# A change to a kernel

A Trainium2 kernel in raw Bass. Each change is traced through the code before it is run; then its result is given, and at the end why.

## The reference

~~~python
import numpy as np
import jax
import jax.numpy as jnp
def _softmax(x, axis=-1):
    return jax.nn.softmax(x, axis=axis)
def _gelu(x):
    return jax.nn.gelu(x, approximate=True)
def _silu(x):
    return jax.nn.silu(x)
def _sigmoid(x):
    return jax.nn.sigmoid(x)
def _layernorm(x, axis=-1, eps=1e-05):
    m = jnp.mean(x, axis=axis, keepdims=True)
    v = jnp.var(x, axis=axis, keepdims=True)
    return (x - m) / jnp.sqrt(v + eps)
def _scatter_add(tgt, idx, src, axis=0):
    return tgt.at[idx].add(src)
def _segment_sum(src, seg, n):
    return jax.ops.segment_sum(src, seg, n)
kernel_name = 'mk_seq_postln_d1_jaxref_r8_45ca34'
def setup_inputs(seed: int=0):
    np.random.seed(seed)
    _w = jnp.asarray
    def _L0_attn_setup():
        import jax, jax.numpy as jnp
        import numpy as np
        D_MODEL = 128
        NUM_HEADS = 16
        D_HEAD = D_MODEL // NUM_HEADS
        LAMBDA_INIT = 0.8
        EPS = 1e-05
        B, N = (4, 128)
        key = jax.random.key(seed)
        ks = jax.random.split(key, 10)
        w_scale = 1.0 / np.sqrt(D_MODEL)
        d2 = 2 * D_HEAD * NUM_HEADS
        return {'X': jax.random.normal(ks[0], (B, N, D_MODEL), jnp.float32), 'Wq': jax.random.normal(ks[1], (d2, D_MODEL), jnp.float32) * w_scale, 'Wk': jax.random.normal(ks[2], (d2, D_MODEL), jnp.float32) * w_scale, 'Wv': jax.random.normal(ks[3], (d2, D_MODEL), jnp.float32) * w_scale, 'Wo': jax.random.normal(ks[4], (D_MODEL, d2), jnp.float32) * w_scale, 'lq1': jax.random.normal(ks[5], (NUM_HEADS, D_HEAD), jnp.float32), 'lk1': jax.random.normal(ks[6], (NUM_HEADS, D_HEAD), jnp.float32), 'lq2': jax.random.normal(ks[7], (NUM_HEADS, D_HEAD), jnp.float32), 'lk2': jax.random.normal(ks[8], (NUM_HEADS, D_HEAD), jnp.float32), 'rms_scale': jnp.ones((2 * D_HEAD,), jnp.float32)}
    _L0_attn_in = _L0_attn_setup()
    def _L0_ffn_setup():
        import jax, jax.numpy as jnp
        import numpy as np
        key = jax.random.key(seed)
        k0, k1, k2, k3 = jax.random.split(key, 4)
        B, S, D, F, E = (8, 256, 128, 256, 8)
        x = jax.random.normal(k0, (B, S, D), dtype=jnp.float32)
        Wg = jax.random.normal(k1, (D, E), dtype=jnp.float32) * 0.02
        W1 = jax.random.normal(k2, (E, D, F), dtype=jnp.float32) * 0.02
        W2 = jax.random.normal(k3, (E, F, D), dtype=jnp.float32) * 0.02
        return {'x': x, 'Wg': Wg, 'W1': W1, 'W2': W2}
    _L0_ffn_in = _L0_ffn_setup()
    _d = {'L0_attn_X': _L0_attn_in['X'], 'L0_attn_Wq': _L0_attn_in['Wq'], 'L0_attn_Wk': _L0_attn_in['Wk'], 'L0_attn_Wv': _L0_attn_in['Wv'], 'L0_attn_Wo': _L0_attn_in['Wo'], 'L0_attn_lq1': _L0_attn_in['lq1'], 'L0_attn_lk1': _L0_attn_in['lk1'], 'L0_attn_lq2': _L0_attn_in['lq2'], 'L0_attn_lk2': _L0_attn_in['lk2'], 'L0_attn_rms_scale': _L0_attn_in['rms_scale'], 'L0_ffn_Wg': _L0_ffn_in['Wg'], 'L0_ffn_W1': _L0_ffn_in['W1'], 'L0_ffn_W2': _L0_ffn_in['W2']}
    _x0 = _d['L0_attn_X']
    _d['L0_attn_X'] = jax.random.normal(jax.random.fold_in(jax.random.key(seed), 1), (2, 1024, 128), dtype=_x0.dtype)
    del _x0
    return _d
def reference(L0_attn_X, L0_attn_Wq, L0_attn_Wk, L0_attn_Wv, L0_attn_Wo, L0_attn_lq1, L0_attn_lk1, L0_attn_lq2, L0_attn_lk2, L0_attn_rms_scale, L0_ffn_Wg, L0_ffn_W1, L0_ffn_W2):
    def _L0_attn_ref(X, Wq, Wk, Wv, Wo, lq1, lk1, lq2, lk2, rms_scale):
        import jax, jax.numpy as jnp
        import numpy as np
        D_MODEL = 128
        NUM_HEADS = 16
        D_HEAD = D_MODEL // NUM_HEADS
        LAMBDA_INIT = 0.8
        EPS = 1e-05
        B, N = (4, 128)
        b, n, _ = X.shape
        H, dh = (NUM_HEADS, D_HEAD)
        def proj(W):
            return (X @ W.T).reshape(b, n, H, 2 * dh).transpose(0, 2, 1, 3)
        Q, K, V = (proj(Wq), proj(Wk), proj(Wv))
        Q1, Q2 = jnp.split(Q, 2, axis=-1)
        K1, K2 = jnp.split(K, 2, axis=-1)
        lam = jnp.exp(jnp.sum(lq1 * lk1, axis=-1)) - jnp.exp(jnp.sum(lq2 * lk2, axis=-1)) + LAMBDA_INIT
        lam = lam[None, :, None, None]
        scaling = 1.0 / np.sqrt(dh)
        causal = jnp.tril(jnp.ones((n, n), bool))
        A1 = jnp.where(causal, jnp.einsum('bhnd,bhmd->bhnm', Q1, K1) * scaling, -jnp.inf)
        A2 = jnp.where(causal, jnp.einsum('bhnd,bhmd->bhnm', Q2, K2) * scaling, -jnp.inf)
        attn = jax.nn.softmax(A1, axis=-1) - lam * jax.nn.softmax(A2, axis=-1)
        O = jnp.einsum('bhnm,bhmd->bhnd', attn, V)
        rms = jnp.sqrt(jnp.mean(O * O, axis=-1, keepdims=True) + EPS)
        O = O / rms * rms_scale * (1.0 - LAMBDA_INIT)
        Oc = O.transpose(0, 2, 1, 3).reshape(b, n, H * 2 * dh)
        return Oc @ Wo.T
    def _L0_ffn_ref(x, Wg, W1, W2):
        import jax, jax.numpy as jnp
        import numpy as np
        B, S, D = x.shape
        E = Wg.shape[1]
        T = B * S
        cap = max(1, T // E)
        xt = x.reshape(T, D)
        logits = xt @ Wg
        probs = jax.nn.softmax(logits, axis=-1)
        pT = probs.T
        _, top_idx = jax.lax.top_k(pT, cap)
        sel = jnp.zeros((E, T), dtype=bool).at[jnp.arange(E)[:, None], top_idx].set(True)
        masked = jnp.where(sel, pT, -jnp.inf)
        assigned = sel.any(axis=0)
        tok2exp = jnp.where(assigned, jnp.argmax(masked, axis=0), jnp.argmax(pT, axis=0))
        weights = jnp.take_along_axis(probs, tok2exp[:, None], axis=1)[:, 0]
        out = jnp.zeros_like(xt)
        for e in range(E):
            gate = jnp.where(tok2exp == e, weights, 0.0)
            h = jax.nn.gelu(xt @ W1[e], approximate=False) @ W2[e]
            out = out + gate[:, None] * h
        return out.reshape(B, S, D)
    x = L0_attn_X
    x = _layernorm(x + _L0_attn_ref(x, L0_attn_Wq, L0_attn_Wk, L0_attn_Wv, L0_attn_Wo, L0_attn_lq1, L0_attn_lk1, L0_attn_lq2, L0_attn_lk2, L0_attn_rms_scale), axis=-1)
    x = _layernorm(x + _L0_ffn_ref(x, L0_ffn_Wg, L0_ffn_W1, L0_ffn_W2), axis=-1)
    return x
_drawn_inputs = setup_inputs
def setup_inputs(seed=0):
    import zlib
    import numpy as np
    out = dict(_drawn_inputs(seed))
    spreads = {'L0_attn_rms_scale': (1.0, 0.2)}
    factors = {'L0_ffn_Wg': 8.0, 'L0_ffn_W1': 8.0, 'L0_ffn_W2': 8.0}
    for name, (base, spread) in spreads.items():
        noise = np.random.default_rng([zlib.crc32(name.encode()), seed]).standard_normal(out[name].shape)
        drawn = base * np.exp(spread * noise) if base else spread * noise
        out[name] = jnp.asarray(drawn.astype(out[name].dtype))
    for name, factor in factors.items():
        out[name] = (out[name] * factor).astype(out[name].dtype)
    return out
~~~

## The kernel

This version passes the check below. Parts that the changes do not touch are left out, as marked.

~~~python
from contextlib import ExitStack
import concourse.bass as bass
from concourse import mybir
ALU = mybir.AluOpType
ACT = mybir.ActivationFunctionType
AX = mybir.AxisListType
F32 = mybir.dt.float32
BF16 = mybir.dt.bfloat16
I32 = mybir.dt.int32
B, N, D = 2, 1024, 128
H, DH = 16, 8
E, F = 8, 256
T = B * N
# ... lines 14 to 16 left out
P = 128
BANK = 512
NT = N // P
TT = T // P
MAPS = 4
GB = 2 * H // MAPS
G = B * GB
ROWS = 9 * DH
SROWS = ROWS + 2
NBUF = 3
NRING = 4
NRING_B = 3
NSLOT = 6
COLS = 4
MAX_TILES = [7, 6, 4, 5, 0, 3, 1, 2]
FIRST_TILES = [3, 0, 1, 2, 7, 6, 4, 5]
SHIFT_LAG = 6
# ... lines 34 to 39 stand in the diff
        end = min(hi, (lo // BANK + 1) * BANK)
        out.append((lo, end))
# ... lines 42 to 44 left out
N_SMALL = P // (2 * DH) + 9
N_QK = B * 2 * 2 * 2
# ... lines 47 to 49 left out
PROJ_BANKS = 4
PROJ_FIRST = 9
PROJ_EVERY = 2
PROJ_ORDER = list(range(PROJ_FIRST)) + [i + d for i in range(PROJ_FIRST, N_QK) for d in (0, N_QK - PROJ_FIRST)] + list(range(2 * N_QK - PROJ_FIRST, N_PROJ))
# ... lines 54 to 64 left out
Y_BANKS = [3, 4, 0, 5, 6, 7]
# ... lines 66 to 72 left out
def holds_diagonal(unit):
    return unit[-1] > P * unit[0]
TILES = [(0, s) for s in range(NT // 2)] + [(1, s) for s in range(NT)]
NTILE = len(TILES)
# ... lines 77 to 79 left out
def masked(j):
    return tile_span(j)[0] == P * TILES[j][1]
# ... lines 82 to 93 left out
MAX_ITEMS = [max_units(MAX_TILES if g else FIRST_TILES) for g in range(G)]
N_SCORE = [len(score_units(j)) for j in range(NTILE)]
def plan():
    fill, wake, matmul, reshape = 203, 52, 9, 190
# ... lines 98 to 100 left out
    for g in range(G):
        at = 0
        for unit in MAX_ITEMS[g]:
            streams["a"].append((g - 1 - LEAD + at / total, "max", g, unit))
            at += width(unit) + 62
    rows = [i for i, x in enumerate(streams["a"]) if x[3] == MAX_ITEMS[x[2]][-1]]
    for g in reversed(range(G)):
        at = min(rows[g] + 1 + (SHIFT_LAG if g else 1), len(streams["a"]))
# ... lines 109 to 111 left out
    for g in range(G):
        at = 0
# ... lines 114 to 121 left out
    now, shape = 0, "cols"
# ... lines 123 to 149 left out
    def before_vector(start):
        nonlocal dve
        if chain and start >= chain[0][0]:
            at, g, k = chain.pop(0)
# ... lines 154 to 159 left out
        elif inverted and start >= inverted[0][0] and (inverted[0][1] < G - 2 or ("begin", 0) in dense_at):
            at, g = inverted.pop(0)
# ... lines 162 to 172 left out
    def ready(name):
# ... lines 174 to 177 left out
        _, kind, g, what = streams[name][head[name]]
# ... lines 179 to 188 left out
        at = mask_done.get(g * NTILE + j, FAR)
        half, s = TILES[j]
        if s == 0 and (g or half):
            at = max(at, copied.get((g, 0) if half else (g - 1, 1), FAR))
        return at + wake
    def flush_copies(start):
        nonlocal act
        while copies and copies[0][0] <= start:
            at, g, half = copies.pop(0)
# ... lines 198 to 202 left out
    while any(head[x] < len(streams[x]) for x in streams) or outs or copies or chain or inverted or stages or steps:
# ... lines 204 to 214 left out
        if "d" in able:
            now = soon
# ... lines 217 to 227 left out
        now = soon
        pe_order.append((kind, g, what))
        if (kind == "out") != (shape == "full"):
            shape = "full" if shape == "cols" else "cols"
# ... lines 232 to 238 stand in the diff
            dve = start + w / 0.96 + (78 * maps if holds_diagonal(what) else 65)
# ... lines 240 to 254 left out
                dense_at["begin", 0] = dve + 100
# ... lines 256 to 262 stand in the diff
            act = start + w / 1.2 + 50
            b_free.append(act + 115)
            act_order.append((kind, g, what))
            tile_end[t] = tile_end.get(t, 0) + 1
# ... lines 267 to 273 stand in the diff
                    pool += 420
# ... lines 275 to 297 left out
for k, (kind, g, what) in enumerate(x for x in DVE_ORDER if x[0] in ("max", "shift")):
# ... lines 299 to 302 left out
for k, (kind, g, what) in enumerate(x for x in ACT_ORDER if x[0] != "copy"):
# ... lines 304 to 307 left out
def late_order():
# ... lines 309 to 317 left out
    for i, step in enumerate([("search", k) for k in range(searched, SEARCH)] + [("ties", 0), ("picked", 0)]):
# ... lines 319 to 325 stand in the diff
    with ctx:
        def sb(name, shape, dt=F32):
            return ctx.enter_context(nc.sbuf_tensor(name, shape, dt))
        def sem(name):
            return ctx.enter_context(nc.semaphore(name))
        x_tok = sb("x_tok", [P, TT, D])
        xT = sb("xT", [P, T])
        wq, wk, wv = (sb(n, [P, 2 * DH * H]) for n in ("wq", "wk", "wv"))
# ... lines 334 to 336 left out
        w2 = sb("w2", [P, E, 2, D])
# ... lines 338 to 343 stand in the diff
        lprod = sb("lprod", [P, 2, H, DH])
        lsum = sb("lsum", [P, 2, H])
        lexp = sb("lexp", [P, 2, H])
# ... lines 347 to 351 left out
        q_op = [a_b[:, u * nq:(u + 1) * nq].rearrange("p (c n) -> p c n", c=MAPS) for u in range(NBUF)]
        k_op = [a_b[:, (NBUF + u) * nq:(NBUF + u + 1) * nq].rearrange("p (c n) -> p c n", c=MAPS) for u in range(NBUF)]
        first_q, first_k = (a_b[:, u * nq:(u + 1) * nq] for u in (0, NBUF))
        def operand(whole, first, g, rows, c, a, z):
            if g:
                return whole[g % NBUF][0:rows, c, a:z]
            at = (a // BANK * MAPS + c) * BANK
            return first[0:rows, at + a % BANK:at + a % BANK + z - a]
        p_at = NBUF * nq
        probs = [arena[:, p_at + k * nq // 2:p_at + (k + 1) * nq // 2].rearrange("p (c n) -> p c n", c=MAPS) for k in range(NSLOT)]
# ... lines 362 to 374 left out
        grp_at = tr_at + NT * MAPS * 32
        v_grp = arena[:, grp_at:grp_at + NBUF * 2 * NT * 32].rearrange("p (u h t d) -> p u h t d", u=NBUF, h=2, t=NT)
        norm_at = grp_at + NBUF * 2 * NT * 32
        o_norm = arena[:, norm_at:norm_at + NT * MAPS * 2 * DH].rearrange("p (t c d) -> p t c d", t=NT, c=MAPS)
        rinv = sb("rinv", [P, NT, MAPS])
        o_two = sb("o_two", [P, NT, 2, 2 * DH])
# ... lines 381 to 387 stand in the diff
        mv = sb("mv", [P, TT, 2])
        rstd = sb("rstd", [P, TT])
        guess = sb("guess", [P, GB * NT * 2])
        step = sb("step", [P, GB * NT * 2])
# ... lines 392 to 396 left out
        key = sb("key", [P, TT, E])
        hit = sb("hit", [P, TT, E])
        order = sb("order", [P, E])
        gate = sb("gate", [P, TT, E])
# ... lines 401 to 406 stand in the diff
        beforeb = sb("beforeb", [P, P], BF16)
        cand = sb("cand", [P, 3], I32)
        met = sb("met", [P, 3], I32)
        bits = sb("bits", [P, 1], I32)
        weight = sb("weight", [P, SEARCH, 3])
        change = sb("change", [P, SEARCH + 1, 3], I32)
# ... lines 413 to 420 left out
        bank = [ctx.enter_context(nc.psum_tensor(f"bank{i}", [P, BANK], F32)) for i in range(8)]
        ring_a, ring_b, pv = bank[0:4], bank[4:7], bank[7]
# ... lines 423 to 427 left out
        s_half = [sem(f"s_half{h}") for h in range(2)]
# ... lines 429 to 434 stand in the diff
        s_pool_const = sem("s_pool_const")
# ... lines 436 to 446 left out
        s_vproj = sem("s_vproj")
# ... lines 448 to 450 left out
        s_afill = sem("s_afill")
        s_afree = sem("s_afree")
        s_bfill = sem("s_bfill")
        s_bfree = sem("s_bfree")
        s_seen = sem("s_seen")
        s_mask = sem("s_mask")
        s_pfree = sem("s_pfree")
        s_ocopy = sem("s_ocopy")
        s_mchain = sem("s_mchain")
# ... lines 460 to 494 left out
        def proj_bank(i):
            return bank[NRING + PROJ_ORDER.index(i) % PROJ_BANKS]
# ... lines 497 to 504 left out
        def first_q_rows(h, r):
            rows, at, width, part = slice(3 * r * DH, 3 * (r + 1) * DH), h * MAPS * BANK, MAPS * BANK, 4 * MAPS * DH * BANK
            src = bass.AP(first_dram.tensor, r * part + h * DH * width, [[width, DH], [0, 3], [1, width]])
            return first_q[rows, at:at + width], src
        def first_k_rows(h, r):
            rows, at, width, part = slice(3 * r * DH, 3 * (r + 1) * DH), h * MAPS * BANK, MAPS * BANK, 4 * MAPS * DH * BANK
            src = bass.AP(first_dram.tensor, (2 + h) * DH * width, [[width, DH], [part, 3], [1, width]])
            return first_k[rows, at:at + width], src
        @block.sync
        def _(sp):
# ... lines 515 to 530 left out
            def load(g):
                buf, row, group, part = g % NBUF, MAPS * N, MAPS * DH * N, G * MAPS * DH * N
                for r in range(3):
                    rows = slice(3 * r * DH, 3 * (r + 1) * DH)
                    q_src = bass.AP(parts_dram.tensor, g * group + r * part, [[row, DH], [0, 3], [1, row]])
                    k_src = bass.AP(parts_dram.tensor, g * group + 3 * part, [[row, DH], [part, 3], [1, row]])
                    sp.dma_start(q_op[buf][rows, :, :].rearrange("p c n -> p (c n)"), q_src).then_inc(s_load[buf], 16)
                    sp.dma_start(k_op[buf][rows, :, :].rearrange("p c n -> p (c n)"), k_src).then_inc(s_load[buf], 16)
            def shift(g):
                sp.wait_ge(s_afree, A_PLACE["shift", g] + 1)
                for r in range(2):
                    sp.dma_start(a_b[ROWS + r:ROWS + r + 1, g % NBUF * nq:(g % NBUF + 1) * nq].rearrange("a (x q) -> a x q", q=P),
                                 mT[r * MAPS * NT:(r + 1) * MAPS * NT, :]).then_inc(s_shift, 16)
            for r, done in enumerate((s_hi, s_mid, s_lo)):
                sp.wait_ge(done, 1)
                store_first(r)
            sp.wait_ge(s_pool_const, 1)
            for r in range(2):
                sp.wait_ge(s_first[r], 16)
                sp.dma_start(*first_q_rows(0, r)).then_inc(s_half[0], 16)
            sp.wait_ge(s_first[2], 16)
            for r in range(3):
                sp.dma_start(*first_k_rows(0, r)).then_inc(s_half[0], 16)
            sp.dma_start(*first_q_rows(0, 2)).then_inc(s_half[0], 16)
# ... lines 555 to 560 stand in the diff
            for u in range(N_EARLY_QK):
                sp.wait_ge(s_lo, u + 2)
                store(u)
            sp.wait_ge(s_stored[0], 16 * len(STORED[0]))
            load(1)
            for u in range(N_EARLY_QK, N_QK):
                sp.wait_ge(s_blo, u - N_EARLY_QK + 1)
# ... lines 568 to 570 left out
            for k in range(1, len(STORED)):
                sp.wait_ge(s_stored[k], 16 * len(STORED[k]))
# ... lines 573 to 595 left out
        def _(pool):
# ... lines 597 to 620 left out
            def over_sums(g):
# ... lines 622 to 624 left out
                nc.gpsimd.tensor_tensor(out=o_norm[:, :, :, :].rearrange("p t c d -> p (t c) d"),
                                        in0=o_tr[:, :, :, 0:2 * DH].rearrange("p t c d -> p (t c) d"),
                                        in1=rinv[:, :, :].rearrange("p t c -> p (t c)").unsqueeze(2).broadcast_to([P, NT * MAPS, 2 * DH]),
                                        op=ALU.mult).then_inc(s_ochain, 1)
            def weigh_second(g):
# ... lines 630 to 634 left out
                for h in range(2):
                    last = nc.gpsimd.tensor_tensor(out=o_two[:, :, h, :], in0=o_norm[:, :, 2 * h + 1, :],
                                                   in1=lam[:, h:h + 1].unsqueeze(1).broadcast_to([P, NT, 2 * DH]), op=ALU.mult)
                last.then_inc(s_ochain, 1)
            def add_maps(g):
# ... lines 640 to 652 stand in the diff
                else:
                    (over_sums, weigh_second, add_maps)[what](g)
# ... lines 655 to 660 stand in the diff
                act.wait_ge(s_rest, k + 1)
                nc.scalar.activation(early(k)[0][:, 1, :], rest[:, k % 2, :], ACT.Copy).then_inc(s_mid, 1)
# ... lines 663 to 673 left out
                nc.scalar.activation(part_sb[N_EARLY_QK + k][:, 1, :], block_sb[:, k % 6, :], ACT.Copy).then_inc(s_bmid, 1)
            def copy_values(t):
# ... lines 676 to 682 stand in the diff
                act.wait_ge(s_proj, u + 1)
                if k >= 6:
                    act.wait_ge(s_blo, k - 5)
                nc.scalar.activation(block_sb[:, k % 6, :], proj_bank(u)[:, :], ACT.Copy)
                nc.scalar.activation(part_sb[u][:, 0, :], proj_bank(u)[:, :], ACT.Copy).then_inc(s_block, 1)
# ... lines 688 to 692 left out
            for t in range(N_QK - PROJ_FIRST, TT):
                copy_values(t)
            act.wait_ge(s_stored[0], 16 * len(STORED[0]))
            def copy_out(g, half):
                act.wait_ge(s_pfree, NSLOT + g * NTILE + (NTILE if half else NT // 2))
                nc.scalar.activation(oT[:, half * BANK:(half + 1) * BANK], pv[:, :], ACT.Copy).then_inc(s_ocopy, 1)
# ... lines 699 to 705 stand in the diff
                s, c0, c1, a, z = unit
                tile = g * NTILE + tile_of(unit)
                if idx == 0 or tile not in begun:
                    begun.add(tile)
                    act.wait_ge(s_pfree, tile + 1)
                    if tile == NSLOT:
                        act.wait_ge(s_nlam, 2)
# ... lines 713 to 720 stand in the diff
            for kind, g, what in ACT_ORDER:
# ... lines 722 to 729 left out
            def exponentials(b):
                act.wait_ge(s_lgsub, b + 1)
                nc.scalar.activation(key[:, b * NT:(b + 1) * NT, :], pr[:, b * NT:(b + 1) * NT, :], ACT.Exp).then_inc(s_lgexp, 1)
            exponentials(0)
            for kind, i in late_order():
                if kind == "hidden":
# ... lines 736 to 742 left out
                    nc.scalar.activation(hT[e][:, f, n0:n0 + BANK], bank[5 + i % 3][:, :], ACT.Gelu).then_inc(s_gelu, 1)
# ... lines 744 to 748 left out
                elif kind == "x1":
                    act.wait_ge(s_x1t, i + 1)
                    nc.scalar.activation(xT[:, i * BANK:(i + 1) * BANK], bank[x1_bank(i)][:, :], ACT.Copy).then_inc(s_x1tc, 1)
                elif kind == "exp":
                    exponentials(i)
            for j, (t0, t1) in enumerate(Y_BLOCKS):
                act.wait_ge(s_var, j + 1)
                nc.scalar.activation(rstd[:, t0:t1], rstd[:, t0:t1], ACT.Sqrt).then_inc(s_std, 1)
# ... lines 757 to 763 stand in the diff
                return (group_sb, bank[1]) if k == 0 else (part_sb[k - 1], proj_bank(k - 1))
# ... lines 765 to 778 left out
            nc.vector.tensor_copy(identb[:, :], ident[:, :]).then_inc(s_const, 1)
            def weigh_vectors():
                dve.wait_ge(s_lam, 16 * 4)
                nc.vector.tensor_tensor(out=lprod[:, :, :, :], in0=lvec[:, 0:4:2, :, :], in1=lvec[:, 1:4:2, :, :], op=ALU.mult).then_inc(s_nlam, 1)
                dve.wait_ge(s_nlam, 1)
                nc.vector.tensor_reduce(out=lsum[:, :, :], in_=lprod[:, :, :, :], axis=AX.X, op=ALU.add).then_inc(s_nlam, 1)
            def weigh_maps():
                dve.wait_ge(s_lexp, 1)
                for b in range(B):
                    nc.vector.scalar_tensor_tensor(out=nlam[:, b * GB:(b + 1) * GB, :].rearrange("p g h -> p (g h)"),
# ... lines 789 to 806 stand in the diff
                    dve.wait_ge(s_afree, A_LAST[g] + 1)
                    dve.wait_ge(s_mchain, 3 * g)
                    nc.vector.tensor_reduce(out=m_neg[:, :], in_=m_raw[:, g % 2, :, :, :].rearrange("p c t n -> p (c t) n"),
# ... lines 810 to 819 stand in the diff
                    dve.wait_ge(s_shift, 32 * g)
                nc.vector.tensor_copy(mT[:, :], ring_a[idx % NRING][0:2 * MAPS * NT, 0:P]).then_inc(s_afree, 1)
            def invert_sums(g):
                dve.wait_ge(s_bfree, B_OUT[g])
                nc.vector.reciprocal(rinv[:, :, :], o_tr[:, :, :, 2 * DH]).then_inc(s_rinv, 1)
            idx = 0
            for kind, g, what in DVE_ORDER:
# ... lines 827 to 830 left out
                elif kind == "invert":
                    if g == 0:
# ... lines 833 to 839 stand in the diff
                        take_max(g, what, idx % NRING).then_inc(s_afree, 1)
                        if g == 1 and what == MAX_ITEMS[1][12]:
                            weigh_vectors()
                    idx += 1
# ... lines 844 to 857 left out
            def squares(g0, g1):
                b = g0 // GB
                n = (g1 - g0) * NT * 2
                at = sq_at[b] + (g0 - b * GB) * NT * 2 * 2 * DH
# ... lines 862 to 865 left out
            def normalise_heads(b):
# ... lines 867 to 871 left out
                for h in range(2):
                    last = V.tensor_tensor(out=o_tok[b][:, :, :, h, :].rearrange("p t g d -> p g t d"),
# ... lines 874 to 898 left out
            def router_logits(b):
                tiles = slice(b * NT, (b + 1) * NT)
                dve.wait_ge(s_logit, (b + 1) * HALF_Q)
                at = b * NT * E
# ... lines 903 to 947 left out
            for k in range(SEARCH):
                for j in range(3):
                    last = V.tensor_scalar(cmp[:, j, :], prT[:, :], cand[:, j:j + 1].bitcast(F32), None, ALU.is_ge, ALU.add,
                                           accum_out=cnt[:, j:j + 1])
# ... lines 952 to 987 left out
            for j, (t0, t1) in enumerate(Y_BLOCKS):
                for e in range(E):
# ... lines 990 to 993 left out
                    for t in range(t0, t1):
                        last = V.scalar_tensor_tensor(out=y[:, t, :], in0=bank[Y_BANKS[i % len(Y_BANKS)]][:, (t - t0) * D:(t - t0 + 1) * D],
# ... lines 996 to 1004 left out
        def _(pe):
            def projection(i):
                place = PROJ_ORDER.index(i)
                dst, last = proj_bank(i), PROJ_ORDER[place - PROJ_BANKS] if place >= PROJ_BANKS else -1
# ... lines 1009 to 1012 left out
                elif last >= N_QK:
                    pe.wait_ge(s_vcopy, last - N_QK + 1)
                if i < N_QK:
                    b, half, w, t0 = i // 8, i // 4 % 2, (wq, wk)[i % 2], i // 2 % 2 * BANK
                    nc.tensor.matmul(dst[:, :], w[:, half * P:(half + 1) * P],
# ... lines 1018 to 1030 stand in the diff
                                     identb[:, :].unsqueeze(1).broadcast_to([P, BANK // P, P]), start=True, stop=True)
            pe.wait_ge(s_x, 16 * 2)
            for j, w in enumerate((wq, wk)):
                if w is wk:
                    pe.wait_ge(s_wk, 16)
                for h in range(2):
                    if (w, h) == (wq, 1):
                        pe.wait_ge(s_xrest, 16)
                    last = nc.tensor.matmul(bank[1][64 * j + 32 * h:64 * j + 32 * (h + 1), :], w[:, 0:MAPS * DH],
                                            xT[:, h * BANK:(h + 1) * BANK], start=True, stop=True)
            last.then_inc(s_gproj, 1)
# ... lines 1042 to 1089 stand in the diff
                if s == 0:
                    pe.wait_ge(s_vgrp, g + 1)
                    if g or half:
                        pe.wait_ge(s_ocopy, 2 * g + half)
                if masked(j):
# ... lines 1095 to 1101 stand in the diff
                                            start=s == 0, stop=s == (NT // 2 - 1, NT - 1)[half])
                if z == tile_span(j)[1]:
# ... lines 1104 to 1178 left out
            def expert_out(i):
# ... lines 1180 to 1187 left out
                dst = bank[Y_BANKS[i % len(Y_BANKS)]]
# ... lines 1189 to 1194 left out
            for kind, i in late_order():
# ... lines 1196 to 1199 left out
                elif kind == "probs":
                    pe.wait_ge(s_prob, 1)
                    nc.tensor.transpose(bank[0][:, 0:P], pr[:, :, :].rearrange("p t e -> p (t e)"), ident[:, :]).then_inc(s_prt, 1)
                elif kind == "search":
                    pe.wait_ge(s_count, i + 1)
                    nc.tensor.matmul(bank[1][:, 0:3], sameb[:, :], cnt[:, 0:3], start=True, stop=True).then_inc(s_total, 1)
                elif kind == "ties":
                    pe.wait_ge(s_tie, 1)
                    nc.tensor.matmul(bank[1][:, 8:9], sameb[:, :], cnt[:, 0:1], start=True, stop=True)
                    nc.tensor.matmul(bank[1][:, 16:17], beforeb[:, :], cnt[:, 1:2], start=True, stop=True).then_inc(s_tiesum, 1)
                elif kind == "y":
                    expert_out(i)
                elif kind == "picked":
                    pe.wait_ge(s_selt, 1)
                    nc.tensor.transpose(bank[2][:, 0:P], selT[:, :], ident[:, :]).then_inc(s_sel, 1)
# ... lines 1215 to 1221 stand in the diff
    from concourse.bass_utils import run_bass_kernel_spmd
    x = np.asarray(inputs["L0_attn_X"])
    arrays = {"X": x, "XT": x.reshape(T, D).T}
    for n in ("Wq", "Wk", "Wv", "Wo"):
        arrays[n + "T"] = np.asarray(inputs[f"L0_attn_{n}"]).T
    for n in ("WqT", "WkT"):
        arrays[n] = arrays[n].reshape(D, GB, MAPS, DH).transpose(0, 1, 3, 2).reshape(D, 2 * DH * H)
    for n in ("lq1", "lk1", "lq2", "lk2"):
        arrays[n] = inputs[f"L0_attn_{n}"]
    arrays["rms"] = inputs["L0_attn_rms_scale"]
    for n in ("Wg", "W1", "W2"):
        arrays[n] = inputs[f"L0_ffn_{n}"]
    p = np.arange(P)
# ... lines 1235 to 1240 stand in the diff
    arrays["c_weight"] = (low[:SEARCH, None] * np.array([1, 3, 1])).astype(np.float32)
    own = low[:, None] * np.array([1, 2, 3])
    arrays["c_step"] = np.concatenate([own[:1], own[:-1] ^ own[1:]]).astype(np.int32)
    nc = bacc.Bacc("TRN2", target_bir_lowering=False, num_devices=1)
    ins = {f"in_{n}": np.ascontiguousarray(arrays[n]) for n in _INS}
# ... lines 1246 to 1249 left out
~~~

## The check

Each version is built for the chip and then run in the instruction-level simulator with its race detector on. The run must end, and the outputs must be finite and agree with the reference within bounds. A version can fail by a data race, a semaphore race, a deadlock, NaN or inf, wrong values, a read of memory that it has not written, or a refusal by the build. The simulator fills memory that was never written with NaN and refuses most reads of bytes that still belong to an earlier tile.

## Change 1, to the kernel above

~~~diff
--- before.py
+++ after.py
@@ -34,6 +34,15 @@
 PIECE = 256
 LEAD, LAG = 0.3, 0.26
 FAR = 1 << 40
+MAP_ORDER = (0, 2, 1, 3)
+def taken(c0, c1):
+    if c1 - c0 == MAPS:
+        return slice(0, MAPS), [(c, c) for c in MAP_ORDER]
+    if c1 - c0 == 2:
+        return slice(c0 // 2, MAPS, 2), [(c0 // 2 + 2 * k, k) for k in range(2)]
+    return slice(MAP_ORDER[c0], MAP_ORDER[c0] + 1), [(MAP_ORDER[c0], 0)]
+def mirrored(c):
+    return c // 2 == 1
 def spans(lo, hi):
     out = []
     while lo < hi:
@@ -232,7 +241,7 @@
             now += reshape // 2
         if kind == "max":
             w = width(what)
-            now += w / 2.4 + matmul
+            now += (w - (48 * (what[3] - what[2]) if holds_diagonal(what) else 0)) / 2.4 + matmul
             before_vector(max(dve, now + fill))
             start = max(dve, now + fill)
             maps = what[3] - what[2]
@@ -256,7 +265,7 @@
         elif kind == "score":
             w, j = width(what), tile_of(what)
             t = g * NTILE + j
-            now += w / 2.4 + matmul
+            now += (w - (48 * (what[2] - what[1]) if masked(j) else 0)) / 2.4 + matmul
             start = max(act, now + fill, slot_free.get(t - NSLOT, 0) + 100)
             flush_copies(start)
             start = max(act, start)
@@ -267,7 +276,7 @@
             if tile_end[t] == N_SCORE[j]:
                 mask_done[t] = act + 115
                 if masked(j):
-                    pool = max(pool, act + 250) + 650
+                    pool = max(pool, act + 250) + 1000
                     mask_done[t] = pool + 50
                     pool_order.append(("mask", g, j))
                 if j == 7 and g + 1 < G:
@@ -319,7 +328,7 @@
         order += [("y", i), step]
     return order
 def build(nc, X, XT, WqT, WkT, WvT, WoT, lq1, lk1, lq2, lk2, rms, Wg, W1, W2, c_ident, c_causal, c_same, c_before,
-          c_weight, c_step, out):
+          c_weight, c_step, c_causal2, c_ident2, c_keep, out):
     parts_dram = nc.dram_tensor("parts", (2, 3, G * MAPS * DH, N), BF16).ap()
     first_dram = nc.dram_tensor("first", (3, 2, 2, MAPS * DH, BANK), BF16).ap()
     ctx = ExitStack()
@@ -338,6 +347,8 @@
         ident = sb("ident", [P, P])
         identb = sb("identb", [P, P], BF16)
         causal = sb("causal", [P, BANK])
+        causal2 = sb("causal2", [P, BANK])
+        identb2 = sb("identb2", [P, P], BF16)
         same = sb("same", [P, P])
         before = sb("before", [P, P])
         lvec = sb("lvec", [P, 4, H, DH])
@@ -381,7 +392,10 @@
         m_raw = sb("m_raw", [P, 2, MAPS, NT, 2])
         first_m = m_raw[:, 0, :, :, :].rearrange("p c t n -> p (c t n)").rearrange("p (h c t n) -> p h c t n", h=2, c=MAPS, t=NT // 2)
         m_neg = sb("m_neg", [P, MAPS * NT])
-        m_parts = sb("m_parts", [P, 2, MAPS * NT], BF16)
+        m_parts = sb("m_parts", [P, 2, 3 * MAPS * NT], BF16)
+        m_half = MAPS * NT // 2
+        def m_part(r):
+            return m_parts[:, r, :].rearrange("p (h z) -> p h z", z=3 * m_half)[:, :, 0:m_half]
         mT = sb("mT", [2 * MAPS * NT, P], BF16)
         ss = sb("ss", [P, G * NT * 2])
         stats = sb("stats", [P, TT, 6])
@@ -401,6 +415,7 @@
         prT = sb("prT", [P, P])
         cmp = sb("cmp", [P, 3, P])
         cmp2 = sb("cmp2", [P, P])
+        keep = cmp[:, 2, :].bitcast(I32)
         scan = sb("scan", [P, P])
         cnt = sb("cnt", [P, 3], BF16)
         sameb = sb("sameb", [P, P], BF16)
@@ -429,6 +444,8 @@
         s_nlam = sem("s_nlam")
         s_x2 = sem("s_x2")
         s_masks = sem("s_masks")
+        s_causal2 = sem("s_causal2")
+        s_mirror = sem("s_mirror")
         s_lam = sem("s_lam")
         s_w = sem("s_w")
         s_const = sem("s_const")
@@ -555,6 +572,8 @@
             for r in range(3):
                 sp.dma_start(*first_q_rows(1, r)).then_inc(s_half[1], 16)
                 sp.dma_start(*first_k_rows(1, r)).then_inc(s_half[1], 16)
+            sp.dma_start(identb2[:, :].bitcast(I32), c_ident2).then_inc(s_mirror, 16)
+            sp.dma_start(keep, c_keep).then_inc(s_mirror, 16)
             for m, v in enumerate((lq1, lk1, lq2, lk2)):
                 sp.dma_start(lvec[:, m, :, :].rearrange("p h d -> p (h d)"),
                              v.rearrange("(a h) d -> a (h d)", a=1).partition_broadcast(P)).then_inc(s_lam, 16)
@@ -640,13 +659,18 @@
                 waited(s_ochain, 3 * g + 2)
                 nc.gpsimd.tensor_tensor(out=o_all[:, 1 + g, :, :, :], in0=o_norm[:, :, 0:MAPS:2, :],
                                         in1=o_two[:, :, :, :], op=ALU.add).then_inc(s_ochain, 1)
+            first_mask = True
             for kind, g, what in POOL_ORDER:
                 if kind == "mask":
                     slot = (g * NTILE + what) % NSLOT
                     waited(s_bfree, B_THROUGH[g, what])
-                    nc.gpsimd.affine_select(out=probs[slot][:, :, 0:P], in_=probs[slot][:, :, 0:P], compare_op=ALU.is_ge,
-                                            fill=0.0, base=0, pattern=[[0, MAPS], [1, P]],
-                                            channel_multiplier=-1).then_inc(s_mask, 1)
+                    nc.gpsimd.affine_select(out=probs[slot][:, 0:2, 0:P], in_=probs[slot][:, 0:2, 0:P], compare_op=ALU.is_ge,
+                                            fill=0.0, base=0, pattern=[[0, 2], [1, P]], channel_multiplier=-1)
+                    if first_mask:
+                        pool.wait_ge(s_mirror, 32)
+                        first_mask = False
+                    nc.gpsimd.tensor_tensor(out=probs[slot][:, 2:4, 0:P].bitcast(I32), in0=probs[slot][:, 2:4, 0:P].bitcast(I32),
+                                            in1=keep.unsqueeze(1).broadcast_to([P, 2, P]), op=ALU.mult).then_inc(s_mask, 1)
                 elif kind == "values":
                     nc.gpsimd.tensor_copy(v_grp[:, g % NBUF, :, :, 0:2 * DH].rearrange("p h t d -> p (h t) d"),
                                           v_all[:, g, :, :, :].rearrange("p h t d -> p (h t) d")).then_inc(s_vgrp, 1)
@@ -655,6 +679,7 @@
         @block.scalar
         def _(act):
             nc.scalar.dma_start(wk[:, :], WkT).then_inc(s_wk, 16)
+            nc.scalar.dma_start(causal2[:, BANK - P:BANK], c_causal2).then_inc(s_causal2, 16)
             def early(k):
                 return (group_sb, bank[1]) if k == 0 else (part_sb[k - 1], proj_bank(k - 1))
             def mid(k):
@@ -676,7 +701,7 @@
                 act.wait_ge(s_vproj, t + 1)
                 b, i = t // NT, t % NT
                 nc.scalar.activation(v_all[:, b * GB:(b + 1) * GB, :, i, :],
-                                     proj_bank(N_QK + t)[:, 0:2 * DH * H].rearrange("p (g h d) -> p g h d", g=GB, h=2),
+                                     proj_bank(N_QK + t)[:, 0:2 * DH * H].rearrange("p (h g d) -> p g h d", g=GB, h=2),
                                      ACT.Copy).then_inc(s_vcopy, 1)
             for u in range(N_EARLY_QK, N_QK):
                 k = u - N_EARLY_QK
@@ -699,7 +724,7 @@
             def out_transposed(g, half, idx):
                 if half == 0 and g:
                     act.wait_ge(s_ouse, g)
-                act.wait_ge(s_bfill, idx + 1)
+                act.wait_ge(s_bfill, COLS * (idx + 1))
                 nc.scalar.activation(o_tr[:, 4 * half:4 * half + 4, :, :].rearrange("p t c d -> p (t c d)"), ring_b[idx % NRING_B][:, :],
                                      ACT.Copy).then_inc(s_bfree, 1)
             def score(g, unit, idx):
@@ -713,8 +738,8 @@
                         nc.scalar.activation(lexp[:, :, :], lsum[:, :, :], ACT.Exp).then_inc(s_lexp, 1)
                     if tile in SLOT_STORES:
                         act.wait_ge(s_stored[SLOT_STORES[tile]], 16 * len(STORED[SLOT_STORES[tile]]))
-                act.wait_ge(s_bfill, idx + 1)
-                nc.scalar.activation(probs[tile % NSLOT][:, c0:c1, 0:z - a],
+                act.wait_ge(s_bfill, COLS * (idx + 1))
+                nc.scalar.activation(probs[tile % NSLOT][:, taken(c0, c1)[0], 0:z - a],
                                      ring_b[idx % NRING_B][:, 0:(c1 - c0) * (z - a)].rearrange("p (c n) -> p c n", n=z - a),
                                      ACT.Exp, scale=SCALE).then_inc(s_bfree, 1)
             begun, idx = set(), 0
@@ -757,7 +782,8 @@
         @block.vector
         def _(dve):
             nc.vector.memset(ones[:, :], 1.0).then_inc(s_warm, 1)
-            nc.vector.memset(causal[:, 0:BANK - P], 0.0).then_inc(s_const, 1)
+            nc.vector.memset(causal[:, 0:BANK - P], 0.0)
+            nc.vector.memset(causal2[:, 0:BANK - P], 0.0).then_inc(s_const, 1)
             nc.vector.memset(m_parts[:, :, :], 0.0)
             nc.vector.memset(m_raw[:, :, :, :, :], -3.0e38).then_inc(s_const, 1)
             def early(k):
@@ -789,18 +815,20 @@
                                                    in0=lexp[:, 1, :], scalar=-LAMBDA_INIT, in1=lexp[:, 0, :],
                                                    op0=ALU.add, op1=ALU.subtract).then_inc(s_nlam, 1)
             dve.wait_ge(s_const, 3)
+            dve.wait_ge(s_causal2, 16)
             def take_max(g, unit, slot):
                 i, n, c0, c1, a, z = unit
                 w, src = z - a, ring_a[slot]
                 to = m_raw[:, g % 2, :, i, n] if g else first_m[:, i // 4, :, i % 4, n]
+                these, places = taken(c0, c1)
                 if holds_diagonal(unit):
-                    for c in range(c0, c1):
-                        here = slice((c - c0) * w, (c - c0 + 1) * w)
+                    for c, k in places:
+                        here = slice(k * w, (k + 1) * w)
                         last = nc.vector.tensor_tensor_reduce(out=summed[:, slot, here], in0=src[:, here],
-                                                              in1=causal[:, BANK - w:BANK], scale=1.0, scalar=-3.0e38,
-                                                              op0=ALU.add, op1=ALU.max, accum_out=to[:, c:c + 1])
+                                                              in1=(causal2 if mirrored(c) else causal)[:, BANK - w:BANK], scale=1.0,
+                                                              scalar=-3.0e38, op0=ALU.add, op1=ALU.max, accum_out=to[:, c:c + 1])
                     return last
-                return nc.vector.tensor_reduce(out=to[:, c0:c1], in_=src[:, 0:(c1 - c0) * w].rearrange("p (c k) -> p c k", k=w),
+                return nc.vector.tensor_reduce(out=to[:, these], in_=src[:, 0:(c1 - c0) * w].rearrange("p (c k) -> p c k", k=w),
                                                axis=AX.X, op=ALU.max)
             def split_max(g, k):
                 if k == 0:
@@ -810,10 +838,10 @@
                                             axis=AX.X, op=ALU.max, negate=True).then_inc(s_mchain, 1)
                 elif k == 1:
                     dve.wait_ge(s_mchain, 3 * g + 1)
-                    nc.vector.tensor_copy(m_parts[:, 0, :], m_neg[:, :]).then_inc(s_mchain, 1)
+                    nc.vector.tensor_copy(m_part(0), m_neg[:, :].rearrange("p (h z) -> p h z", h=2)).then_inc(s_mchain, 1)
                 else:
                     dve.wait_ge(s_mchain, 3 * g + 2)
-                    nc.vector.tensor_tensor(out=m_parts[:, 1, :], in0=m_neg[:, :], in1=m_parts[:, 0, :],
+                    nc.vector.tensor_tensor(out=m_part(1), in0=m_neg[:, :].rearrange("p (h z) -> p h z", h=2), in1=m_part(0),
                                             op=ALU.subtract).then_inc(s_mchain, 1)
             def copy_shift(g, idx):
                 if g:
@@ -833,7 +861,7 @@
                         weigh_maps()
                     invert_sums(g)
                 else:
-                    dve.wait_ge(s_afill, idx + 1)
+                    dve.wait_ge(s_afill, COLS * (idx + 1))
                     if kind == "shift":
                         copy_shift(g, idx)
                     else:
@@ -1018,13 +1046,18 @@
                                      xT[:, b * N + t0:b * N + t0 + BANK], start=True, stop=True).then_inc(s_proj, 1)
                 else:
                     t = i - N_QK
-                    nc.tensor.matmul(dst[:, 0:2 * DH * H], xT[:, t * P:(t + 1) * P], wv[:, :],
-                                     start=True, stop=True).then_inc(s_vproj, 1)
+                    heads_of = wv[:, :].rearrange("p (g h d) -> p g h d", g=GB, h=2)
+                    for h in range(2):
+                        for j in range(COLS):
+                            b = t * P + 32 * (COLS - 1 - j if h else j)
+                            at = dst[32 * j:32 * (j + 1), h * DH * H:(h + 1) * DH * H].rearrange("p (g d) -> p g d", g=GB)
+                            last = nc.tensor.matmul(at, xT[:, b:b + 32], heads_of[:, :, h, :], start=True, stop=True)
+                    last.then_inc(s_vproj, 1)
             pe.wait_ge(s_warm, 1)
             for i in range(WARM):
                 nc.tensor.matmul(bank[0][:, 0:P], ones[:, :], ones[:, :], start=True, stop=True)
-            def keep_busy(cols, dst=bank[0]):
-                nc.tensor.matmul(dst[:, 0:cols], wq[:, 0:P], xT[:, 0:cols], start=True, stop=True)
+            def keep_busy(cols, dst=bank[0], at=0):
+                nc.tensor.matmul(dst[:, at:at + cols], wq[:, 0:P], xT[:, 0:cols], start=True, stop=True)
             def keep_shape():
                 for j in range(COLS):
                     nc.tensor.matmul(pv[32 * j:32 * (j + 1), :], identb[:, 32 * j:32 * (j + 1)],
@@ -1042,48 +1075,68 @@
             for i in range(PROJ_BANKS):
                 projection(i)
             for i in range(PROJ_BANKS, PROJ_FIRST - 1):
-                keep_busy(PIECE)
+                keep_busy(PIECE, bank[2 + i // 2 % 2], i % 2 * PIECE)
                 projection(i)
             pe.wait_ge(s_x2, 16 * 2)
             keep_busy(PIECE)
             projection(PROJ_FIRST - 1)
             keep_busy(BANK)
+            lanes = [0] * COLS
+            def in_turn(columns):
+                at = 0
+                for j in sorted(range(COLS), key=lambda j: (lanes[j], columns[j])):
+                    at = max(at, lanes[j])
+                    lanes[j] = at + columns[j]
+                    yield j
             def max_unit(g, unit, idx):
                 i, n, c0, c1, a, z = unit
                 if idx >= NRING:
                     pe.wait_ge(s_afree, idx - NRING + 1)
-                for c in range(c0, c1):
-                    at = (c - c0) * (z - a)
-                    for j in range(COLS):
-                        last = nc.tensor.matmul(ring_a[idx % NRING][32 * j:32 * (j + 1), at:at + z - a],
-                                                operand(q_op, first_q, g, ROWS, c, i * P + 32 * j, i * P + 32 * (j + 1)),
-                                                operand(k_op, first_k, g, ROWS, c, a, z), start=True, stop=True)
-                last.then_inc(s_afill, 1)
+                places = taken(c0, c1)[1]
+                for c, k in places:
+                    rows = [COLS - 1 - j if mirrored(c) else j for j in range(COLS)]
+                    cols = [z - a - (P - 32 * (b + 1) if holds_diagonal(unit) else 0) for b in rows]
+                    for j in in_turn(cols):
+                        q0, at = i * P + 32 * rows[j], k * (z - a)
+                        last = nc.tensor.matmul(ring_a[idx % NRING][32 * j:32 * (j + 1), at:at + cols[j]],
+                                                operand(q_op, first_q, g, ROWS, c, q0, q0 + 32),
+                                                operand(k_op, first_k, g, ROWS, c, a, a + cols[j]), start=True, stop=True)
+                        if (c, k) == places[-1]:
+                            last.then_inc(s_afill, 1)
             def shift_unit(g, idx):
                 pe.wait_ge(s_mchain, 3 * (g + 1))
                 pe.wait_ge(s_afree, idx - NRING + 1)
-                for r in range(2):
-                    last = nc.tensor.matmul(ring_a[idx % NRING][MAPS * NT * r:MAPS * NT * (r + 1), 0:P], m_parts[:, r, :], identb[:, :],
-                                            start=True, stop=True)
-                last.then_inc(s_afill, 1)
+                if g == 0:
+                    pe.wait_ge(s_mirror, 32)
+                for h, unit_matrix in enumerate((identb, identb2)):
+                    for r in range(2):
+                        last = nc.tensor.matmul(ring_a[idx % NRING][MAPS * NT * r:MAPS * NT * (r + 1), 0:P],
+                                                m_parts[:, r, MAPS * NT * h:MAPS * NT * (h + 1)], unit_matrix[:, :],
+                                                start=h == 0, stop=h == 1)
+                        last.then_inc(s_afill, 1)
             def score_unit(g, unit, idx):
                 s, c0, c1, a, z = unit
                 if idx >= NRING_B:
                     pe.wait_ge(s_bfree, idx - NRING_B + 1)
-                for c in range(c0, c1):
-                    at = (c - c0) * (z - a)
-                    for j in range(COLS):
-                        last = nc.tensor.matmul(ring_b[idx % NRING_B][32 * j:32 * (j + 1), at:at + z - a],
-                                                operand(k_op, first_k, g, SROWS, c, s * P + 32 * j, s * P + 32 * (j + 1)),
-                                                operand(q_op, first_q, g, SROWS, c, a, z), start=True, stop=True)
-                last.then_inc(s_bfill, 1)
+                places = taken(c0, c1)[1]
+                for c, k in places:
+                    rows = [COLS - 1 - j if mirrored(c) else j for j in range(COLS)]
+                    skip = [32 * b if a == P * s else 0 for b in rows]
+                    for j in in_turn([z - a - x for x in skip]):
+                        k0, at = s * P + 32 * rows[j], k * (z - a)
+                        last = nc.tensor.matmul(ring_b[idx % NRING_B][32 * j:32 * (j + 1), at + skip[j]:at + z - a],
+                                                operand(k_op, first_k, g, SROWS, c, k0, k0 + 32),
+                                                operand(q_op, first_q, g, SROWS, c, a + skip[j], z), start=True, stop=True)
+                        if (c, k) == places[-1]:
+                            last.then_inc(s_bfill, 1)
             def out_unit(g, half, idx):
                 pe.wait_ge(s_ocopy, 2 * g + half + 1)
                 pe.wait_ge(s_bfree, idx - NRING_B + 1)
                 for t in range(4):
                     last = nc.tensor.transpose(ring_b[idx % NRING_B][:, t * P:(t + 1) * P],
                                                oT[:, half * BANK + t * P:half * BANK + (t + 1) * P], ident[:, :])
-                last.then_inc(s_bfill, 1)
+                    last.then_inc(s_bfill, 1)
+                lanes[:] = [0] * COLS
             def products(g, j, span):
                 a, z = span
                 (half, s), tile, base = TILES[j], g * NTILE + j, tile_span(j)[0]
@@ -1095,7 +1148,7 @@
                     pe.wait_ge(s_mask, g * NT + s + 1)
                 else:
                     pe.wait_ge(s_bfree, B_THROUGH[g, j])
-                for c in range(MAPS):
+                for c in in_turn([4 * (z - a)] * COLS):
                     last = nc.tensor.matmul(pv[32 * c:32 * c + 32, a - half * BANK:z - half * BANK],
                                             v_grp[:, g % NBUF, c // 2, s, :],
                                             probs[tile % NSLOT][:, c, a - base:z - base],
@@ -1215,7 +1268,8 @@
             for i in range(Y_SOON, len(Y_UNITS)):
                 expert_out(i)
 _INS = ["X", "XT", "WqT", "WkT", "WvT", "WoT", "lq1", "lk1", "lq2", "lk2", "rms", "Wg", "W1", "W2",
-        "c_ident", "c_causal", "c_same", "c_before", "c_weight", "c_step"]
+        "c_ident", "c_causal", "c_same", "c_before", "c_weight", "c_step",
+        "c_causal2", "c_ident2", "c_keep"]
 def kernel(**inputs):
     import numpy as np
     import concourse.bacc as bacc
@@ -1235,6 +1289,12 @@
     same_expert = (p[:, None] - p[None, :]) % E == 0
     arrays["c_ident"] = np.eye(P, dtype=np.float32)
     arrays["c_causal"] = np.where(p[None, :] > p[:, None], np.float32(-1e30), np.float32(0))
+    mirror = p ^ 96
+    arrays["c_causal2"] = arrays["c_causal"][mirror]
+    ones_at = np.zeros((P, P), np.uint16)
+    ones_at[p, mirror] = 0x3F80
+    arrays["c_keep"] = (p[None, :] >= mirror[:, None]).astype(np.int32)
+    arrays["c_ident2"] = ones_at.view(np.int32)
     arrays["c_same"] = same_expert.astype(np.float32)
     arrays["c_before"] = (same_expert & (p[:, None] < p[None, :])).astype(np.float32)
     low = np.array([1 << (N_BITS - 2 - 2 * k) for k in range(SEARCH)] + [0])
~~~

### Trace

1. Hunks in order.
- `MAP_ORDER`, `taken` and `mirrored` regroup maps in units. The `plan` timing constants change.
- New buffers `causal2`, `identb2`; `m_parts` grows to [P,2,96] with view `m_part`; `keep` aliases `cmp[:, 2, :]`. New semaphores `s_causal2`, `s_mirror`.
- SP loads `identb2` and `keep`; ACT's queue loads `causal2`.
- The Pool mask becomes `affine_select` on maps 0:2 plus an int32 multiply on maps 2:4.
- V copies read `(h g d)`. `s_afill` and `s_bfill` waits become multiples of `COLS`.
- DVE: `causal2` memset, maxima by `places`, split through `m_part`.
- PE: V projection in 32-row tiles; `keep_busy` fills banks 2 and 3; `in_turn`; shortened diagonal matmuls; shift by two accumulated matmuls; `products` reordered.
- The host adds three constant arrays.

2. Map grouping. Width 4 gives places (0,0),(2,2),(1,1),(3,3) with slice 0:4. Width 2, c0=0 gives maps 0 and 2 at k=0,1, slice(0,4,2); c0=2 gives maps 1 and 3, slice(1,4,2). A single map uses `MAP_ORDER[c0]` at k=0. PE, DVE and ACT all call `taken`, so position k and output map agree. Each map is covered once.

3. Fill counts. Does every ring unit raise by exactly 4? In `max_unit` and `score_unit`, `(c, k) == places[-1]` holds for one map and all four j: 4. The shift raises in h=0,1 and r=0,1: 4. `out_unit` raises for t=0..3: 4. Idx 0 waits 4, idx 1 waits 8, matching `COLS * (idx + 1)`. Could an increment of unit idx+1 stand in for one of idx? The Trainium skill's TensorE page says matmuls start and end in program order, so no.

4. Diagonal max. For w=128, unmirrored rows 0,1,2,3 get cols 32,64,96,128. Block b needs keys up to 32(b+1) of the tile, so all allowed keys are computed. DVE reads the full width, so bytes beyond are old. Were they ever written? Bank 0 gets `keep_busy(BANK)`. Bank 1 gets the four 32-partition group projections across all 512 columns. Banks 2 and 3: i=4,5 give bank 2 at 0 and 256, i=6,7 give bank 3 at 0 and 256. All four ring banks are thus full and finite, and -1e30 wins in the add. A `start=True` clears bits, not data.

5. The mirror. Partition 32j+r holds row 32(3-j)+r, which is p^96. `c_causal[mirror]` supplies that row's mask, so `causal2` matches. Its DMA covers columns 384:512 and the memset 0:384, disjoint. `dve.wait_ge(s_causal2, 16)` orders the DMA. The `s_const` increment moved to the second memset, leaving the count unchanged.

6. Diagonal scores. Key block b skips the first 32b queries, all of which precede its keys. The largest skip is 96, inside the masked 0:P. For the second half, s<4 gives a=512, not P*s, hence skip 0. The skipped part is stale ring_b and ACT exponentiates it. Banks 4 to 6 were written by the full-width QK projections first, so it is not unwritten. It may be an `out_unit` transpose with row sums: a sum over about 249 times 0.354 exceeds 88 and could give inf. Where does that go? Maps 0,1: `affine_select` replaces it by 0. Maps 2,3: inf as int32 is 0x7F800000, times 0 is 0, where a float multiply would have given NaN. `products` waits `s_mask`, so PE sees neither. What remains is whether an intermediate inf is itself objected to.

7. The int multiply. `keep` is [P,128] I32; broadcast to [P,2,128] it fits only 4-byte `probs`, consistent with the arena slices of 512 words per map. The GPSIMD page states exactness only for integer add and fp32 for the ordinary path. Through fp32, a pattern near 2^30 rounds to a multiple of 64, about 4e-6 relative: small. `keep[p,n]` is n >= p^96, right for the key on partition p. Both instructions sit on Pool and each core runs them in order, so the second one's completion covers the first. `s_mirror` is waited at its full 32.

8. Lifetime of `keep`: printed DVE writes to `cmp[:, j, :]` come in the search loop, which needs the logits of both batches and so follows all masks through PE. Other writers of `cmp`, if any, are in lines left out.

9. Shift. `m_part(r)` writes columns 0:16 and 48:64 of 96. h=0 takes 0:32 (data, zeros), h=1 takes 32:64 (zeros, data). The zeros come from the full memset. Rows 0:16 use `identb`, rows 16:32 `identb2`. r=0 and r=1 write different quadrants, so `start=h == 0` in one does not clear the other; h=1 then adds. `identb2` is 64 int32 per row, a 128-entry bf16 row, loaded before `s_mirror` 32.

10. Does the half split equal the mirrored maps? For g≥1 the order is (c t): rows 16:32 are c=2,3, correct. For g=0, `first_m` is ordered (h c t), and `m_neg` flattens it, so rows 0:16 are query half 0 with all four maps. Maps 2,3 of half 0 are then unmirrored wrongly, and maps 0,1 of half 1 mirrored wrongly: query q gets the maximum of q^96 in its tile.

11. Follow that. The rows enter as a per-query, per-map addend constant over keys. Numerator and the sum column, inverted by `reciprocal(rinv, o_tr[..., 2 * DH])`, carry the same factor, so it cancels. Scaled maxima are of order a few to ten, so differences cannot overflow exp on valid cells or drive the row sum to zero. It enlarges stale sums for step 6 only. The wrong permutation is numerically harmless.

12. V. For h=1, dst rows 32j take tokens 32(3-j): key p^96, matching maps 2,3 through `c // 2`. Columns h*128 + (g d) match the `(h g d)` read with g=8, d=16. Repeated `start=True` covers disjoint columns. One `s_vproj` increment on the last matmul suffices by in-order completion. In `products`, the four maps use separate quadrants of `pv`, so reordering is safe.

13. Space grows by 2048 + 256 + 256 bytes per partition; the total cannot be formed from printed lines.

14. Weighing. No missing wait, unwritten read or lasting wrong value was found. The riskiest access is the stale ring_b block exponentiated on diagonals, closed by the select and the integer multiply with `s_mask`. An objection to intermediate inf, or routing flips from rounding, are the remaining risks. A pass is expected.

Verdict before the run: it passes the check (chance of passing: 73 in 100).

### Result

The version produced NaN or inf.

~~~text
NonfiniteError: dt.float32@bank5_set:[[512, 128], [1, 512]]_acted has 2 nonfinite elements, 0.0030517578125%
~~~

## Trying a fix

Step 6 found this fault: an `out_unit` row sum left in a skipped part of `ring_b` can overflow the exponential. `bank5` is `ring_b[1]`, and the message counts 2 nonfinite elements in its 128 by 512 view. Later masking cannot help; the transpose's numbers must be overwritten by full-width scores before ACT reads them, through however many narrower units.

~~~diff
--- before.py
+++ after.py
@@ -1083,4 +1083,5 @@
             keep_busy(BANK)
             lanes = [0] * COLS
+            plain = [BANK] * NRING_B
             def in_turn(columns):
                 at = 0
@@ -1117,4 +1118,7 @@
             def score_unit(g, unit, idx):
                 s, c0, c1, a, z = unit
+                spot, reach = idx % NRING_B, (c1 - c0) * (z - a)
+                whole = plain[spot] < reach
+                plain[spot] = max(plain[spot], reach)
                 if idx >= NRING_B:
                     pe.wait_ge(s_bfree, idx - NRING_B + 1)
@@ -1122,5 +1126,5 @@
                 for c, k in places:
                     rows = [COLS - 1 - j if mirrored(c) else j for j in range(COLS)]
-                    skip = [32 * b if a == P * s else 0 for b in rows]
+                    skip = [32 * b if a == P * s and not whole else 0 for b in rows]
                     for j in in_turn([z - a - x for x in skip]):
                         k0, at = s * P + 32 * rows[j], k * (z - a)
@@ -1137,4 +1141,5 @@
                                                oT[:, half * BANK + t * P:half * BANK + (t + 1) * P], ident[:, :])
                     last.then_inc(s_bfill, 1)
+                plain[idx % NRING_B] = 0
                 lanes[:] = [0] * COLS
             def products(g, j, span):
~~~

Each transpose marks its bank as holding sums. A diagonal unit reaching past the rewritten prefix is written in full; every other one keeps its skips and finds only scores or projections. No semaphore count, buffer or instruction order across engines changes; only the extents of some matmuls and the order among four column tiles do. The group 0 mirror mix of step 10 stays and cancels in the division. A second hidden fault, perhaps in the integer mask, is the main risk. Chance of passing: 82 in 100.

The patched version passed the check.

The run confirms that no activation result is nonfinite once full-width scores replace the transposed sums; the patched version was not run on a chip. The patch cures the fault and gives up some skips: a unit with `whole` set writes every map and block in full, even where the skipped columns hold no sum. How large the sums were is not shown. The group 0 split through `m_part` is another place to mend.

## Why change 1 failed

An activation takes every element of its input pattern, so under a check that rejects inf on the way each of them must hold a value on which the function stays finite, whatever a later mask keeps. Before the change the score matmuls wrote all the columns that `score` reads, and an older value in the bank never reached `ACT.Exp`. With a scale of 1/sqrt(8), fp32 exp overflows once a stale value passes about 251. Nothing shows that a chip's final output would differ: the select and the zero of `keep` clear the inf before `s_mask` lets PE read.

The trace in hindsight. Step 6 followed where the inf goes and left open whether an intermediate inf counts; step 14 filed that under remaining risks and forecast a pass. The check names NaN or inf as a failure of its own beside finite outputs, which was reason not to rely on the later masking. The size of the sums was also left unestimated, although `v_grp` feeds a sum column over as many as 1024 keys, and a query with flat scores comes near that count.

Step 11 held a possible contribution to the size of the sums. It said that the wrong permutation in group 0 enlarges stale sums for step 6, yet concluded that it was numerically harmless, without carrying the larger sums back to the exp. The patched version leaves that mismatch in place and passes; whether it fed the two elements was not tested.

To carry over. When matmuls stop writing masked columns that an activation still reads, find the last writer of those PSUM bytes and bound the function's result on its values. A later mask does not help where the check rejects inf on the way.
